# A change to a kernel

A Trainium2 kernel in raw Bass. Each change is traced through the code before it is run; then its result is given, and at the end why.

## The inputs

From the reference program:

~~~python
kernel_name = 'mk_seq_postln_d2_jaxref_r4_9a4b2d'
~~~

The reference program's inputs, by name, type and shape:

~~~text
L0_attn_x: float32 [2, 2048, 256]
L0_attn_rms1_w: float32 [256]
L0_attn_rms2_w: float32 [256]
L0_attn_in_proj_w: float32 [1024, 256]
L0_attn_conv_w: float32 [512, 4]
L0_attn_conv_b: float32 [512]
L0_attn_x_proj_w: float32 [48, 512]
L0_attn_dt_proj_w: float32 [512, 16]
L0_attn_dt_proj_b: float32 [512]
L0_attn_A_log: float32 [512, 16]
L0_attn_D_skip: float32 [512]
L0_attn_out_proj_w: float32 [256, 512]
L0_attn_fc1_w: float32 [512, 256]
L0_attn_fc1_b: float32 [512]
L0_attn_fc2_w: float32 [512, 512]
L0_attn_fc2_b: float32 [512]
L0_attn_fc3_w: float32 [256, 512]
L0_attn_fc3_b: float32 [256]
L0_ffn_Wr: float32 [256, 8]
L0_ffn_Wg: float32 [8, 256, 128]
L0_ffn_Wu: float32 [8, 256, 128]
L0_ffn_Wd: float32 [8, 128, 256]
L0_ffn_Sg: float32 [256, 256]
L0_ffn_Su: float32 [256, 256]
L0_ffn_Sd: float32 [256, 256]
L0_ffn_expert_bias: float32 [8]
L1_attn_Wq: float32 [256, 256]
L1_attn_Wk: float32 [256, 256]
L1_attn_Wv: float32 [256, 256]
L1_attn_Wo: float32 [256, 256]
L1_ffn_ln_g: float32 [256]
L1_ffn_ln_b: float32 [256]
L1_ffn_w_qkv_l: float32 [256, 1536]
L1_ffn_w_out_l: float32 [512, 256]
L1_ffn_null_q: float32 [256]
L1_ffn_rt_q: float32 [1, 256]
L1_ffn_rt_kv: float32 [1, 256]
L1_ffn_rms_g: float32 [256]
L1_ffn_w_q_h: float32 [256, 512]
L1_ffn_w_kv_h: float32 [256, 8, 128]
L1_ffn_null_kv: float32 [2, 8, 64]
L1_ffn_w_out_h: float32 [512, 256]
~~~

## The kernel

This version passes the check below. Parts that the changes do not touch are left out, as marked.

~~~python
import math
from contextlib import ExitStack
import concourse.bass as bass
from concourse import mybir
F32 = mybir.dt.float32
BF16 = mybir.dt.bfloat16
F32R = mybir.dt.float32r
I32 = mybir.dt.int32
U32 = mybir.dt.uint32
ALU = mybir.AluOpType
ACT = mybir.ActivationFunctionType
AXX = mybir.AxisListType.X
P = 128
# ... lines 14 to 18 left out
GT = 4
# ... lines 20 to 33 left out
    def chain(self, ins):
        self.then(ins)
        self.wait()
# ... lines 37 to 45 left out
    def sb(self, name, shape, dt=F32):
        return self.ctx.enter_context(self.nc.sbuf_tensor(f"{self.tag}_{name}", shape, dt))
# ... lines 48 to 84 left out
        A = Alloc(nc, ctx, "co")
# ... lines 86 to 109 left out
    st.chain(v.tensor_tensor(out=rest, in0=src, in1=dst[0:rows, :], op=ALU.subtract))
    st.then(v.tensor_copy(dst[32:32 + rows, :], rest))
    st.chain(v.tensor_copy(part, rest))
    st.chain(v.tensor_tensor(out=rest, in0=rest, in1=part, op=ALU.subtract))
# ... lines 114 to 116 left out
    st.chain(v.tensor_tensor(out=mv[:, :, 0], in0=mv[:, :, 0], in1=mv[:, :, 0], op=ALU.mult))
    st.chain(v.tensor_tensor(out=mv[:, :, 0], in0=mv[:, :, 0], in1=mv[:, :, 1], op=ALU.add))
    return v.tensor_scalar(mv[:, :, 1], mv[:, :, 0], RMS_EPS, None, ALU.add)
def mamba_phase(nc, X, K, I):
    with ExitStack() as ctx:
        A = Alloc(nc, ctx, "ma")
# ... lines 123 to 156 left out
        bank = [A.ps(f"bank{k}") for k in range(2)]
        S = {n: A.sem(n) for n in (
            "x_first", "x_rest", "w_in", "a_exp", "ln_one", "a_neg", "made", "diags", "front", "scan", "tail",
            "var1", "rstd1_done", "xs1_full", "turned1", "xT1_full", "halo", "u_proj", "u_out", "conv_done", "u_full", "dbc_done", "dbc_out",
            "bc_parts", "dt_raw", "ramp_out", "dt_abs", "ex_done", "w_done", "rest_done", "log_done",
            "dt_done", "wdt_done", "bc_ready", "b_spread", "c_spread", "decay_done", "c_copied", "drive_done", "scan_done", "read_done", "joined", "read_used",
            "gated", "mixed", "x1_full", "x1_added", "z_proj", "z_out", "var2", "rstd2_done", "xs2_full", "turned2", "xT2_full",
# ... lines 164 to 247 left out
        def _(pe):
# ... lines 249 to 347 left out
            def body(i, tail, front):
                def spread(n, rows, bank_, free, name):
# ... lines 350 to 419 left out
        def _(act):
# ... lines 421 to 427 left out
            def turned(name, gain, i):
                for hh in range(DH):
                    act.wait_ge(S["turned" + name], DH * i + hh + 1)
                    a.activation(xT[:, hh, :], bank[hh][:, :], ACT.Copy, scale=gain[:, hh:hh + 1]).then_inc(S[f"xT{name}_full"], 1)
            def projected(f):
                act.wait_ge(S["halo"], f + 1)
                for m in range(MB):
                    act.wait_ge(S["u_proj"], MB * f + m + 1)
                    a.activation(ubuf[:, m, CONV - 1:], bank[m % 2][:, :], ACT.Copy).then_inc(S["u_out"], 1)
# ... lines 437 to 458 left out
            def mixed(i, k):
                    act.wait_ge(S["mixed"], 2 * i + k + 1)
                    a.activation(xs[:, 2 * k:2 * k + 2, :], bank[k][:, :].rearrange("p (j d) -> p j d", d=D), ACT.Copy).then_inc(S["x1_full"], 1)
# ... lines 462 to 465 left out
            def rows_out(f):
                act.wait_ge(S["dbc_done"], f + 1)
                a.activation(dbc, bank[0][0:48, :], ACT.Copy).then_inc(S["dbc_out"], 1)
# ... lines 469 to 478 left out
            def body(i, tail, front):
# ... lines 480 to 485 left out
                def copies(n):
# ... lines 487 to 489 left out
                    a.activation(cs[n % 2][:, :], spread_c[:, :], ACT.Copy).then_inc(S["c_copied"], 1)
# ... lines 491 to 550 left out
        def _(dve):
# ... lines 552 to 682 left out
            for m in range(MB):
                v.tensor_scalar(diag_skip[:, m, :], K["ident"][:, :], skip[:, m:m + 1], None, ALU.mult).then_inc(S["diags"], 1)
# ... lines 685 to 702 left out
E = 8
# ... lines 704 to 706 left out
def moe_phase(nc, X, K, Wr, Wg, Wu, Wd, Sg, Su, Sd, expert_bias):
    with ExitStack() as ctx:
        A = Alloc(nc, ctx, "moe")
# ... lines 710 to 718 left out
        rank = A.sb("rank", [P, GT, E])
# ... lines 720 to 726 left out
        lg, spread = A.ps("lg"), A.ps("spread")
        sems = ("w_in", "ready", "xg_full", "turned", "xT_full", "logits", "routing", "splitting", "norming", "gap", "halves", "weights",
                "rwT_turned", "gated", "upped", "silued", "spreaded", "h_done", "out_done", "var", "rstd_done", "y_done", "tanh", "w_high", "w_split", "x_high", "x_split", "h_full", "h_high", "h_split", "h_rounded", "x_rounded", "w_rounded")
        S = {n: A.sem(n) for n in sems}
# ... lines 731 to 755 left out
        def _(pool):
# ... lines 757 to 759 left out
            def fetch(i):
                nc.gpsimd.tensor_copy(xg[:, :, :], X[:, bass.ds(i * GT, GT), :]).then_inc(S["xg_full"], 1)
# ... lines 762 to 791 left out
                        t = nc.tensor.transpose(gate[hh][:, j * P:(j + 1) * P], xg[:, j, hh * P:(hh + 1) * P], K["ident"][:, :])
# ... lines 793 to 819 left out
                            t = nc.tensor.transpose(spread[0:E, j * P:(j + 1) * P], rw[:, j, :], K["ident"][:, :])
# ... lines 821 to 853 left out
        def _(act):
            def turned(i):
                for hh in range(DH):
                    act.wait_ge(S["turned"], DH * i + hh + 1)
                    nc.scalar.activation(xT[:, hh, :], gate[hh][:, :], ACT.Copy).then_inc(S["xT_full"], 1)
# ... lines 859 to 869 left out
            def rounded(i, n):
                act.wait_ge(S["h_high"], UNITS * i + n + 1)
                nc.scalar.activation(h2[0][:, order[n], :], raw[:, n % 2, :], ACT.Copy).then_inc(S["h_rounded"], 1)
            def x_rounded(i):
                for hh in range(DH):
                    act.wait_ge(S["x_high"], DH * i + hh + 1)
                    nc.scalar.activation(x2[0][:, hh, :], xraw[:, hh, :], ACT.Copy).then_inc(S["x_rounded"], 1)
            nc.scalar.preload_act_table_set("silu_and_others")
            def weights_rounded(ks):
                for k in ks:
                    act.wait_ge(S["w_high"], k + 1)
                    nc.scalar.activation(PIECES[k][1], raw[:, k % 2, :], ACT.Copy).then_inc(S["w_rounded"], 1)
# ... lines 882 to 893 left out
        def _(dve):
            v = nc.vector
            def routing(i):
# ... lines 897 to 910 left out
                v.tensor_tensor(out=km[:, :], in0=m1[:, :], in1=m2[:, :], op=ALU.subtract).then_inc(S["gap"], 1)
# ... lines 912 to 918 left out
            def unit(i, n):
# ... lines 920 to 926 left out
                if u < E:
                    dve.wait_ge(S["spreaded"], E * i + u + 1)
                    v.tensor_tensor(out=now, in0=now, in1=spread[:, :], op=ALU.mult).then_inc(S["h_done"], 1)
# ... lines 930 to 954 left out
            def body(i, first_, last):
# ... lines 956 to 973 left out
                for b in range(2):
# ... lines 975 to 977 left out
                    v.tensor_tensor(out=y[:, 2 * b:2 * b + 2, :], in0=turn[b][:, :].rearrange("p (j d) -> p j d", d=D),
                                    in1=X[:, bass.ds(i * GT + 2 * b, 2), :], op=ALU.add).then_inc(S["y_done"], 1)
# ... lines 980 to 997 left out
HW = 512
HT = HW // P
# ... lines 1000 to 1002 left out
def banded_phase(nc, X, K, tag, W, heads, scale, shift, valid, norm=None, add=None, out=None):
# ... lines 1004 to 1014 left out
    with ExitStack() as ctx:
        A = Alloc(nc, ctx, tag)
# ... lines 1017 to 1031 left out
        nmax, sums, inv = ([A.sb(f"{n}{k}", [P, heads]) for k in range(2)] for n in ("nmax", "sums", "inv"))
# ... lines 1033 to 1038 left out
        bank = [A.ps(f"bank{k}") for k in range(8)]
        score, turned, outT = bank[0:4], bank[4:6], bank[6:8]
        S = {n: A.sem(n) for n in (
            "w_in", "made", "xs_full", "turned", "xT_full", "proj", "proj_out", "v_done", "v_out", "halo", "var", "rstd_done",
            "q_copied", "v_copied", "masked", "scored", "maxed", "exped", "inverted", "scaled", "prob_turned", "probT_full", "outT_done",
            "mixed_full", "out_done", "y_done", "x_done", "picks", "picked0", "picked1",
            "var1", "rstd1_done", "last", "kept", "stored", "started", "groups")}
# ... lines 1046 to 1058 left out
        MIX, PROJECT, ADD, WRITE = (1, 3, 4, 6) if twin else (1, 2, 2, 3)
# ... lines 1060 to 1074 left out
        def _(pool):
# ... lines 1076 to 1098 left out
            def prepare(b, cc, k, half=0):
# ... lines 1100 to 1103 left out
                if add:
                    g.tensor_copy(pick[k][:, :], add[1][:, bass.ds(c, 1)]).then_inc(S["picks"], 1)
# ... lines 1106 to 1117 left out
                g.tensor_copy(vs[k][:, :, :], V[:, bass.ds(cc, 2), :]).then_inc(S["v_copied"], 1)
            def gather(k):
                if add:
                    g.indirect_dma_start(out=picked[k][:, :], out_offset=None, in_=add[0],
                                         in_offset=bass.IndirectOffsetOnAxis(ap=pick[k][:, 0:1], axis=0)).then_inc(S[f"picked{k}"], 16)
# ... lines 1123 to 1147 left out
        def _(pe):
# ... lines 1149 to 1159 left out
            def scores(b, c, k, p, first=False):
                j = k * pairs + p
                n = b * CHUNKS + c
                pe.wait_ge(S["exped"], n * pairs + (0 if first else p - 3))
                if p == 0:
                    pe.wait_ge(S["q_copied"], n + 1)
                    pe.wait_ge(S["masked"], n + 1)
                t.matmul(score[j % 4][:, :], identb[:, :], mask[k][:, :].unsqueeze(1).to_broadcast([P, 2, KEYS]),
                         start=True, stop=False)
                for a in range(2):
                    ins = t.matmul(score[j % 4][:, a * KEYS:(a + 1) * KEYS], qs[k][:, head(p, a), :],
                                   KT[:, key_block(p, a), bass.ds(c * P, KEYS)], start=False, stop=(a == 1))
                ins.then_inc(S["scored"], 1)
# ... lines 1173 to 1185 left out
            def mixes(b, c, k, p):
                j = k * pairs + p
                n = b * CHUNKS + c
                pe.wait_ge(S["probT_full"], n * pairs + p + 1)
                if p == 0:
                    pe.wait_ge(S["y_done"], n - 1) if k else pe.wait_ge(S["y_done"], b * CHUNKS + before(c))
                    pe.wait_ge(S["v_copied"], n + 1)
                base, m = base_of(p), block_of(p, 0)
                for a in range(1 if twin else 2):
                    for kt in range(2):
                        h = p if twin else head(p, a)
                        ins = t.matmul(outT[k][base:base + rows, (m + a) * P:(m + a + (2 if twin else 1)) * P], vs[k][:, kt, h * rows:(h + 1) * rows],
                                       probT[j % 2][:, 2 * kt:2 * kt + 2, :].rearrange("p a q -> p (a q)") if twin else probT[j % 2][:, 2 * kt + a, :],
                                       start=(kt == 0), stop=(kt == 1), tile_position=(0, base))
                ins.then_inc(S["outT_done"], 1)
            before = lambda c: c - 1 if not isinstance(c, int) or c else 0
            def project(n, k):
                pe.wait_ge(S["mixed_full"], n + 1)
# ... lines 1204 to 1251 left out
        def _(act):
            a_ = nc.scalar
            act.wait_ge(S["w_in"], LOADED)
            act.wait_ge(S["made"], made_steps[0])
            def exps(n, k, p, first):
                j = k * pairs + p
                act.wait_ge(S["maxed"], n * pairs + p + 1)
# ... lines 1259 to 1262 left out
                for a in range(2):
                    h = head(p, a)
                    ins = a_.activation(prob[j % 4][:, a, :], score[j % 4][:, a * KEYS:(a + 1) * KEYS], ACT.Exp,
                                        bias=nmax[k][:, h:h + 1], accum_out=sums[k][:, h:h + 1])
                ins.then_inc(S["exped"], 1)
            def scales(n, k, p):
                act.wait_ge(S["inverted"], n * pairs + p + 1)
                for a in range(2):
                    h = head(p, a)
                    now = prob[(k * pairs + p) % 4][:, a, :]
                    ins = a_.activation(now, now, ACT.Copy, scale=inv[k][:, h:h + 1])
# ... lines 1274 to 1283 left out
            with act.Fori(0, BATCH) as b:
                with act.Fori(0, SGROUPS) as s:
# ... lines 1286 to 1288 left out
                    for hh in range(DH):
                        act.wait_ge(S["turned"], DH * i + hh + 1)
                        dst = xT[:, hh, halo:halo + GN]
                        if norm:
                            ins = a_.activation(dst, bank[hh][:, :], ACT.Identity, scale=gain[:, hh:hh + 1], bias=bias[:, hh:hh + 1])
                        else:
                            ins = a_.activation(dst, bank[hh][:, :], ACT.Copy)
                        ins.then_inc(S["xT_full"], 1)
                    for m in range(2 * KB):
                        act.wait_ge(S["proj"], 2 * KB * i + m + 1)
                        if m >= KB:
                            a_.activation(KT[:, m - KB, bass.ds(s * GN + shift, GN)], bank[2 + m % 2][:, :], ACT.Copy).then_inc(S["proj_out"], 1)
                        else:
                            a_.activation(QT[:, m, bass.ds(s * GN, GN)], bank[2 + m % 2][:, :], ACT.Copy).then_inc(S["proj_out"], 1)
                body(b, 0, True, False)
                with act.Fori(1, BODIES - 1) as c2:
# ... lines 1305 to 1309 left out
        def _(dve):
# ... lines 1311 to 1317 left out
            both = lambda p: slice(head(p, 0), head(p, 1) + 1, head(p, 1) - head(p, 0))
            def maxes(n, k, p, first=False):
# ... lines 1320 to 1324 left out
                v.tensor_reduce(nmax[k][:, hs], score[j % 4][:, :].rearrange("p (a j) -> p a j", j=KEYS), AXX, ALU.max,
                                negate=True).then_inc(S["maxed"], 1)
# ... lines 1327 to 1335 left out
            def invert(n, k, p):
                dve.wait_ge(S["exped"], n * pairs + p + 1)
                v.reciprocal(inv[k][:, both(p)], sums[k][:, both(p)]).then_inc(S["inverted"], 1)
                if not twin:
                    dve.wait_ge(S["inverted"], n * pairs + p + 1)
                    for a in range(2):
                        h = head(p, a)
                        now = prob[(k * pairs + p) % 4][:, a, :]
                        ins = v.tensor_scalar(now, now, inv[k][:, h:h + 1], None, ALU.mult)
                    ins.then_inc(S["scaled"], 1)
            def mix(n, k):
                dve.wait_ge(S["outT_done"], (n + 1) * pairs)
                blocks = outT[k][:, :].rearrange("p (m q) -> p m q", q=P)
                if not twin:
                    v.tensor_copy(mixed[:, :, :], blocks).then_inc(S["mixed_full"], 1)
                    return
                v.tensor_scalar(other[:, :, :], blocks[:, 1::2, :], keep[:, 1:2], None, ALU.mult).then_inc(S["last"], 1)
                dve.wait_ge(S["last"], n + 1)
                v.scalar_tensor_tensor(out=mixed[:, :, :], in0=blocks[:, 0::2, :], scalar=keep[:, 0:1], in1=other[:, :, :],
                                       op0=ALU.mult, op1=ALU.add).then_inc(S["mixed_full"], 1)
            ENDS = 4 if add else 3
            def adds(b, c, n, k):
                st = Steps(dve, S["started"], ENDS, n)
                xc = X[:, bass.ds(n, 1), :].rearrange("p a d -> p (a d)")
# ... lines 1360 to 1368 left out
            def writes(n):
                xc = X[:, bass.ds(n, 1), :].rearrange("p a d -> p (a d)")
                dve.wait_ge(S["rstd1_done"], n + 1)
                v.tensor_scalar(xc, y[:, :], mv1[:, 0, 0:1], rstd1[:, 0:1], ALU.subtract, ALU.mult).then_inc(S["x_done"], 1)
# ... lines 1373 to 1393 left out
            with dve.Fori(0, BATCH) as b:
                if halo:
                    v.memset(xT[:, :, 0:halo], 0.0).then_inc(S["halo"], 1)
                with dve.Fori(0, SGROUPS) as s:
# ... lines 1398 to 1400 left out
                    if norm:
                        xj = lambda j: X[:, bass.ds(i * GT + j, 1), :].rearrange("p a d -> p (a d)")
# ... lines 1403 to 1405 left out
                        for j in range(GT):
                            ins = v.tensor_scalar(xs[:, j, :], xj(j), mv[:, j, 0:1], rstd[:, j:j + 1], ALU.subtract, ALU.mult)
                    else:
                        ins = v.tensor_copy(xs[:, :, :], X[:, bass.ds(i * GT, GT), :])
                    ins.then_inc(S["xs_full"], 1)
                    for j in range(VGROUP):
                        dve.wait_ge(S["v_done"], b * VOUT + s * VGROUP + j + 1)
                        v.tensor_copy(V[:, bass.ds(s * GT + j * VB + (0 if halo else 1), VB), :],
# ... lines 1414 to 1424 left out
                with dve.Fori(1, BODIES - 1) as c2:
# ... lines 1426 to 1433 left out
        made.chain(g.affine_select(out=band[:, :], in_=band[:, :], compare_op=ALU.is_ge, fill=-BIG, base=-1,
                                   pattern=[[1, KEYS]], channel_multiplier=-1))
        made.chain(g.affine_select(out=band[:, :], in_=band[:, :], compare_op=ALU.is_ge, fill=-BIG, base=P,
                                   pattern=[[-1, KEYS]], channel_multiplier=1))
    W = {n: I["L1_attn_W" + n] for n in "qkvo"}
    banded_phase(nc, X, K, "sw", W, heads=16, scale=0.25, shift=P, valid=valid)
LH, DHD = 8, 64
NQ, NKV = 256, 512
QT_, KVT = NQ // P, NKV // P
K_EFF = [min(n * 9 / 8, SEQ) for n in (NQ, NKV)]
ITERS = 50
UNROLL = 7
DT = 8
BT = SEQ // P
PROBLEMS = 2 * BATCH
ROUTES = ((0, QT_), (1, QT_), (2, KVT), (3, KVT))
RANKED = BATCH * (QT_ + KVT)
# ... lines 1451 to 1456 stand in the diff
    with ExitStack() as ctx:
        A = Alloc(nc, ctx, "ro")
        rt = A.sb("rt", [P, 2, D])
        prod = [A.sb(f"prod{k}", [P, DT, D]) for k in range(2)]
        s, d, ex = A.sb("s", [P, PROBLEMS, T]), A.sb("d", [P, PROBLEMS, T]), A.sb("ex", [P, PROBLEMS, T])
# ... lines 1462 to 1464 left out
        ones, before = A.sb("ones", [P, P]), A.sb("before", [P, P])
        kneg = A.sb("kneg", [P, PROBLEMS, 4])
        base = A.sb("base", [P, PROBLEMS, T])
        go_on = A.sb("go_on", [P, PROBLEMS, T])
        iota, ptok = A.sb("iota", [P, NKV]), A.sb("ptok", [P, 1])
        score, key = A.sb("score", [P, PROBLEMS, T]), A.sb("key", [P, PROBLEMS, T])
        digit = A.sb("digit", [P, 4], U32)
        cand, kept, cut = A.sb("cand", [P, PROBLEMS, 4]), A.sb("kept", [P, PROBLEMS, 4]), A.sb("cut", [P, PROBLEMS])
        less = A.sb("less", [P, PROBLEMS * 4, T])
        lt, eq, sel, incl, rank = (A.sb(n, [P, PROBLEMS, T]) for n in ("lt", "eq", "sel", "incl", "rank"))
# ... lines 1475 to 1481 stand in the diff
        S = {n: A.sem(n) for n in ("loaded", "weighed", "summed_up", "spilled", "made", "dve", "maxed", "max_turned", "max_diag", "max_spread", "shifted", "exped",
                                   "summed", "totalled", "logged", "low", "scored", "counted", "tallied", "flagged", "placed", "ties",
                                   "chosen", "vals_full", "hot_full", "hot_used", "listed", "rows_full", "gathered")}
        xd = R["xd"]
        block = ctx.enter_context(nc.Block())
# ... lines 1487 to 1496 left out
        def _(pool):
# ... lines 1498 to 1504 left out
            for r in range(2):
                half = slice(r * BATCH, (r + 1) * BATCH)
                made.then(g.memset(kneg[:, half, :], -(NQ, NKV)[r] / P))
# ... lines 1508 to 1515 left out
            made.chain(g.iota(iota[:, :], pattern=[[1, NKV]], base=0, channel_multiplier=0, allow_small_or_imprecise_dtypes=True))
            made.chain(g.iota(ptok[:, :], pattern=[[0, 1]], base=0, channel_multiplier=1, allow_small_or_imprecise_dtypes=True))
            for q in range(PROBLEMS):
                made.chain(g.tensor_copy(vals[:, q, :, 3], ptok[:, :].to_broadcast([P, T])))
                made.chain(g.iota(vals[:, q, :, 4], pattern=[[P, T]], base=q % BATCH * SEQ, channel_multiplier=0,
# ... lines 1521 to 1523 left out
            for q, blocks in ROUTES:
                for blk in range(blocks):
                    n = SLOT(q, blk)
                    pool.wait_ge(S["rows_full"], PROBLEMS)
                    g.indirect_dma_start(out=R["x"][:, n, :], out_offset=None, in_=xd,
                                         in_offset=bass.IndirectOffsetOnAxis(ap=rows[:, n:n + 1], axis=0)).then_inc(S["gathered"], 16)
            pool.wait_ge(S["gathered"], 16 * RANKED)
        @block.tensor
        def _(pe):
            t = nc.tensor
            pe.wait_ge(S["made"], made_steps[0])
            pe.wait_ge(S["maxed"], 1)
            t.transpose(small[0:PROBLEMS, 0:P], part[:, :], K["ident"][:, :]).then_inc(S["max_turned"], 1)
            pe.wait_ge(S["max_diag"], 1)
            t.matmul(small[:, 0:PROBLEMS], ones[0:PROBLEMS, :], diag[:, :], start=True, stop=True).then_inc(S["max_spread"], 1)
            with pe.Fori(0, (ITERS - 1) // UNROLL) as i7:
# ... lines 1540 to 1543 left out
            with pe.Fori(0, DIGITS // UNROLL) as i7:
                for u in range(UNROLL):
                    pe.wait_ge(S["counted"], i7 * UNROLL + u + 1)
                    t.matmul(small[:, 0:4 * PROBLEMS], ones[:, :], count[:, :], start=True, stop=False)
                    t.matmul(small[:, 0:4 * PROBLEMS], ones[:, :], flat(kneg), start=False, stop=True).then_inc(S["tallied"], 1)
            pe.wait_ge(S["flagged"], 1)
            t.matmul(small[:, 0:PROBLEMS], ones[:, :], part[:, :], start=True, stop=False)
            t.matmul(small[:, 0:PROBLEMS], ones[:, :], kneg[:, :, 0], start=False, stop=True)
            for k, flags in ((1, eq), (2, sel)):
                pe.wait_ge(S["flagged"], k)
                t.matmul(tri[:, 0:PROBLEMS * T], before[:, :], flat(flags), start=True, stop=True)
                t.matmul(tot[:, 0:PROBLEMS * T], ones[:, :], flat(flags), start=True, stop=True).then_inc(S["placed"], 1)
            pe.wait_ge(S["vals_full"], 1)
            for q, blocks in ROUTES:
                for blk in range(blocks):
# ... lines 1559 to 1572 stand in the diff
                ins.then_inc(S["listed"], 1)
        @block.scalar
        def _(act):
            a_ = nc.scalar
            a_.preload_act_table_set("natural_log_exp_and_others")
            tiles = s[:, :, :].rearrange("p (r b) t -> p r (b t)", r=2)
            with act.Fori(0, TILES // DT) as i:
                act.wait_ge(S["weighed"], i + 1)
                for j in range(DT):
                    ins = a_.activation(prod[1][:, j, :], prod[1][:, j, :], ACT.Copy, accum_out=tiles[:, 1, bass.ds(i * DT + j, 1)])
                ins.then_inc(S["summed_up"], 1)
            with act.Fori(0, (ITERS - 1) // UNROLL) as i7:
                for u in range(UNROLL):
                    i = i7 * UNROLL + u
                    act.wait_ge(S["shifted"], i + 1)
                    a_.activation(ex[:, :, :], d[:, :, :], ACT.Exp).then_inc(S["exped"], 1)
                    act.wait_ge(S["totalled"], i + 1)
                    a_.activation(lnt[:, :], totals[:, 0:PROBLEMS], ACT.Ln).then_inc(S["logged"], 1)
            act.wait_ge(S["low"], 1)
            a_.activation(score[:, :, :], d[:, :, :], ACT.Exp).then_inc(S["scored"], 1)
        @block.vector
        def _(dve):
            v = nc.vector
            tt = v.tensor_tensor
            wide = lambda a: over(a[:, :], T)
# ... lines 1598 to 1600 left out
            with dve.Fori(0, TILES // DT) as i:
                st = Steps(dve, S["dve"], 2, i)
                xg = X[:, bass.ds(i * DT, DT), :]
# ... lines 1604 to 1606 left out
                st.chain(v.tensor_reduce(tiles[:, 0, bass.ds(i * DT, DT)], prod[0][:, :, :], AXX, ALU.add))
# ... lines 1608 to 1610 left out
            v.tensor_reduce(part[:, :], s[:, :, :], AXX, ALU.max).then_inc(S["maxed"], 1)
# ... lines 1612 to 1614 left out
            st.chain(v.tensor_reduce(top[:, :], small[0:PROBLEMS, 0:P], AXX, ALU.max))
            v.tensor_scalar(diag[:, :], K["ident"][0:PROBLEMS, 0:PROBLEMS], top[:, 0:1], None, ALU.mult).then_inc(S["max_diag"], 1)
            dve.wait_ge(S["max_spread"], 1)
            st.then(tt(out=s[:, :, :], in0=s[:, :, :], in1=over(small[:, 0:PROBLEMS], T), op=ALU.subtract))
            st.chain(tt(out=na[:, :], in0=first[:, :], in1=small[:, 0:PROBLEMS], op=ALU.subtract))
            start = st.base + st.n
            with dve.Fori(0, (ITERS - 1) // UNROLL) as i7:
                for u in range(UNROLL):
# ... lines 1623 to 1627 left out
                    tt(out=d[:, :, :], in0=d[:, :, :], in1=wide(m), op=ALU.subtract).then_inc(S["shifted"], 1)
                    st.then(tt(out=mk[:, :], in0=m[:, :], in1=logk[:, :], op=ALU.subtract))
# ... lines 1630 to 1637 left out
            st.chain(tt(out=s[:, :, :], in0=s[:, :, :], in1=wide(na), op=ALU.subtract))
# ... lines 1639 to 1643 left out
            with dve.Fori(0, DIGITS // UNROLL) as i7:
                for u in range(UNROLL):
# ... lines 1646 to 1650 left out
                    for c in range(4):
                        ins = tt(out=less[:, c * PROBLEMS:(c + 1) * PROBLEMS, :], in0=key[:, :, :], in1=over(cand[:, :, c], T), op=ALU.is_lt)
# ... lines 1653 to 1657 left out
                    st.chain(v.scalar_tensor_tensor(out=kept[:, :, :], in0=small[:, 0:4 * PROBLEMS].rearrange("p (q c) -> p q c", c=4),
# ... lines 1659 to 1666 left out
            def places():
                st.chain(v.tensor_tensor_scan(flat(incl), flat(go_on), tot[:, 0:PROBLEMS * T], 0.0, ALU.mult, ALU.add))
                st.chain(tt(out=flat(rank), in0=flat(incl), in1=tot[:, 0:PROBLEMS * T], op=ALU.subtract))
                st.chain(tt(out=flat(rank), in0=flat(rank), in1=tri[:, 0:PROBLEMS * T], op=ALU.add))
            dve.wait_ge(S["placed"], 1)
            places()
            st.chain(tt(out=rank[:, :, :], in0=rank[:, :, :], in1=over(small[:, 0:PROBLEMS], T), op=ALU.add))
            st.chain(v.scalar_tensor_tensor(out=sel[:, :, :], in0=rank[:, :, :], scalar=0.0, in1=eq[:, :, :], op0=ALU.is_lt, op1=ALU.mult))
# ... lines 1675 to 1678 left out
            for k in range(3):
                ins = v.tensor_copy(vals[:, :, :, k], d[:, :, :])
                if k < 2:
                    st.chain(ins)
                    st.chain(tt(out=d[:, :, :], in0=d[:, :, :], in1=vals[:, :, :, k], op=ALU.subtract))
# ... lines 1684 to 1686 left out
            places()
            nq = slice(0, BATCH)
            st.chain(tt(out=incl[:, nq, :], in0=rank[:, nq, :], in1=base[:, nq, :], op=ALU.add))
            st.chain(tt(out=incl[:, nq, :], in0=incl[:, nq, :], in1=sel[:, nq, :], op=ALU.mult))
            st.then(v.tensor_scalar(R["pick"][:, :], incl[:, nq, :].rearrange("p b t -> p (b t)"), float(BATCH * NQ), None, ALU.add))
# ... lines 1692 to 1703 stand in the diff
                for blk in range(blocks):
                    n = SLOT(q, blk)
                    st.then(v.tensor_reduce(R["score"][:, n:n + 1], acc[blk][:, 8 * q:8 * q + 3], AXX, ALU.add))
                    with nc.allow_low_precision(reason="whole numbers"):
                        ins = v.tensor_reduce(rows[:, n:n + 1], acc[blk][:, 8 * q + 3:8 * q + 5], AXX, ALU.add)
                ins.then_inc(S["rows_full"], 1)
def heavy_block(nc, X, K, I, R):
    w = lambda n: I["L1_ffn_" + n]
    RT = QT_ + KVT
    with ExitStack() as ctx:
        A = Alloc(nc, ctx, "he")
        wq, wk, wv = (A.sb(n, [P, DH, HW]) for n in ("wq", "wk", "wv"))
        wo, gain = A.sb("wo", [P, HT, D]), A.sb("gain", [P, DH])
        nkey, nval = A.sb("nkey", [P, HT, 2]), A.sb("nval", [LH, HW])
        expand = A.sb("expand", [LH, HT, P])
# ... lines 1719 to 1721 left out
        qT, kvT = A.sb("qT", [P, DH, NQ]), A.sb("kvT", [P, DH, NKV])
        Q, KK, V = A.sb("Q", [P, HT, NQ]), A.sb("K", [P, HT, NKV]), A.sb("V", [P, KVT, HW])
        prob = [A.sb(f"prob{k}", [P, NKV]) for k in range(3)]
        probT = [A.sb(f"probT{k}", [P, KVT, P]) for k in range(2)]
        nsim, nmax, sums, nprob, inv = (A.sb(n, [P, LH]) for n in ("nsim", "nmax", "sums", "nprob", "inv"))
        nprobT, invT = A.sb("nprobT", [LH, P]), A.sb("invT", [LH, P])
        invs, mixed = A.sb("invs", [P, HT, P]), A.sb("mixed", [P, HT, P])
        y = [A.sb(f"y{k}", [P, D]) for k in range(QT_)]
        bank = [A.ps(f"bank{k}") for k in range(8)]
        score, turned, outT, nullT, small = bank[0:3], bank[3:5], bank[5], bank[6], bank[7]
        S = {n: A.sem(n) for n in (
            "w_in", "zeroed", "made", "dve", "var", "rstd_done", "xs_full", "turned", "xT_full", "q_done", "q_out", "k_done", "k_out", "v_done",
            "v_out", "null_scored", "null_out", "scored", "maxed", "exped", "prob_turned", "probT_full", "outT_done", "null_shift",
            "null_exped", "inv_done", "nprob_turned", "nprobT_full", "inv_turned", "invT_full", "null_mixed", "invs_used", "spread", "invs_full",
            "mixed_full", "out_done", "y_full", "stored")}
        block = ctx.enter_context(nc.Block())
        w_kv = w("w_kv_h").rearrange("(h p) e c -> p h e c", p=P)
        heads_of = lambda a: a[:, :, :].rearrange("p h (e c) -> p h e c", c=DHD)
        loads = [(wq[:, :, :], w("w_q_h").rearrange("(h p) e -> p h e", p=P))]
        loads += [(heads_of(wk)[:, hh], w_kv[:, hh, :, 0:DHD]) for hh in range(DH)]
        loads += [(heads_of(wv)[:, hh], w_kv[:, hh, :, DHD:]) for hh in range(DH)]
        loads += [(wo[:, :, :], w("w_out_h").rearrange("(h p) e -> p h e", p=P)),
                  (gain[:, :], w("rms_g").rearrange("(h p) -> p h", p=P))]
        loads += [(nkey[DHD * a:DHD * (a + 1), :, a], w("null_kv")[0].rearrange("(m a) d -> a d m", a=2)[a]) for a in range(2)]
        loads += [(nval[h:h + 1, h * DHD:(h + 1) * DHD], w("null_kv")[1, h:h + 1, :]) for h in range(LH)]
# ... lines 1747 to 1749 left out
        def _(sp):
# ... lines 1751 to 1755 left out
            with sp.Fori(0, BATCH) as b:
                for k in range(QT_):
                    sp.wait_ge(S["y_full"], b * QT_ + k + 1)
                    sp.dma_start(R["out"][bass.ds(b * NQ + k * P, P), :], y[k][:, :]).then_inc(S["stored"], 16)
            sp.wait_ge(S["stored"], 16 * BATCH * QT_)
        @block.gpsimd
        def _(pool):
            g = nc.gpsimd
            g.memset(nkey[:, :, :], 0.0).then_inc(S["zeroed"], 1)
            g.memset(nval[:, :], 0.0).then_inc(S["zeroed"], 1)
# ... lines 1766 to 1774 left out
            with pool.Fori(0, BATCH) as b:
# ... lines 1776 to 1778 left out
        def _(pe):
# ... lines 1780 to 1782 left out
            with pe.Fori(0, BATCH) as b:
                pe.wait_ge(S["xs_full"], b + 1)
                for hh in range(DH):
                    for j in range(QT_):
                        t.transpose(bank[2][:, hh * NQ + j * P:hh * NQ + (j + 1) * P], xs[:, j, hh * P:(hh + 1) * P], K["ident"][:, :])
                    for j in range(KVT):
                        ins = t.transpose(bank[hh][:, j * P:(j + 1) * P], xs[:, QT_ + j, hh * P:(hh + 1) * P], K["ident"][:, :])
                    ins.then_inc(S["turned"], 1)
                pe.wait_ge(S["xT_full"], 2 * DH * (b + 1))
                for m in range(HT):
# ... lines 1793 to 1797 left out
                for m in range(HT):
                    if m >= 2:
                        pe.wait_ge(S["k_out"], HT * b + m - 1)
# ... lines 1801 to 1806 left out
                    for hh in range(DH):
                        ins = t.matmul(bank[j % 2][:, :], kvT[:, hh, j * P:(j + 1) * P], wv[:, hh, :], start=(hh == 0), stop=(hh == DH - 1))
                    ins.then_inc(S["v_done"], 1)
                pe.wait_ge(S["q_out"], QT_ * (b + 1))
                pe.wait_ge(S["k_out"], HT * (b + 1))
                pe.wait_ge(S["v_out"], KVT * (b + 1))
# ... lines 1813 to 1819 stand in the diff
                        t.matmul(score[h % 3][:, :], Q[base:base + DHD, m, tokens], KK[base:base + DHD, m, :], start=True, stop=True,
                                 tile_position=(base, 0)).then_inc(S["scored"], 1)
                    def turns(h):
                        pe.wait_ge(S["exped"], c * LH + h + 1)
                        if h >= 2:
                            pe.wait_ge(S["probT_full"], c * LH + h - 1)
                        for kt in range(KVT):
                            ins = t.transpose(turned[h % 2][:, kt * P:(kt + 1) * P], prob[h % 3][:, kt * P:(kt + 1) * P], K["ident"][:, :])
                        ins.then_inc(S["prob_turned"], 1)
                    def mixes(h):
                        pe.wait_ge(S["probT_full"], c * LH + h + 1)
                        m, base = h // 2, h % 2 * DHD
                        for kt in range(KVT):
# ... lines 1833 to 1865 stand in the diff
                    ins.then_inc(S["out_done"], 1)
        @block.scalar
        def _(act):
            a_ = nc.scalar
            act.wait_ge(S["w_in"], LOADED)
            with act.Fori(0, BATCH) as b:
                for hh in range(DH):
                    act.wait_ge(S["turned"], DH * b + hh + 1)
                    a_.activation(kvT[:, hh, :], bank[hh][:, :], ACT.Copy, scale=gain[:, hh:hh + 1]).then_inc(S["xT_full"], 1)
                for hh in range(DH):
                    a_.activation(qT[:, hh, :], bank[2][:, hh * NQ:(hh + 1) * NQ], ACT.Copy, scale=gain[:, hh:hh + 1]).then_inc(S["xT_full"], 1)
                for n in range(2):
                    act.wait_ge(S["q_done"], 2 * b + n + 1)
                    a_.activation(Q[:, 2 * n:2 * n + 2, :], bank[3 + n][:, :].rearrange("p (m q) -> p m q", m=2), ACT.Copy,
                                  scale=DHD ** -0.5).then_inc(S["q_out"], 1)
                for m in range(HT):
                    act.wait_ge(S["k_done"], HT * b + m + 1)
                    a_.activation(KK[:, m, :], bank[5 + m % 2][:, :], ACT.Copy).then_inc(S["k_out"], 1)
                for k in range(QT_):
                    c = b * QT_ + k
                    for h in range(LH):
                        act.wait_ge(S["maxed"], c * LH + h + 1)
                        if h >= 3:
                            act.wait_ge(S["prob_turned"], c * LH + h - 2)
                        a_.activation(prob[h % 3][:, :], score[h % 3][:, :], ACT.Exp, bias=nmax[:, h:h + 1],
                                      accum_out=sums[:, h:h + 1]).then_inc(S["exped"], 1)
                    act.wait_ge(S["null_shift"], c + 1)
                    a_.activation(nprob[:, :], nprob[:, :], ACT.Exp).then_inc(S["null_exped"], 1)
# ... lines 1894 to 1900 stand in the diff
        def _(dve):
            v = nc.vector
            with dve.Fori(0, BATCH) as b:
                st = Steps(dve, S["dve"], 2 * RT + 3 + QT_ * (LH + 2), b)
                row = lambda j: R["x"][:, bass.ds(b * RT + j, 1), :].rearrange("p a d -> p (a d)")
# ... lines 1906 to 1913 left out
                for j in range(KVT):
                    dve.wait_ge(S["v_done"], KVT * b + j + 1)
                    v.tensor_scalar(V[:, j, :], bank[j % 2][:, :], R["score"][:, bass.ds(b * RT + QT_ + j, 1)], None,
                                    ALU.mult).then_inc(S["v_out"], 1)
                for k in range(QT_):
                    c = b * QT_ + k
                    dve.wait_ge(S["null_scored"], c + 1)
                    v.tensor_scalar(nsim[:, :], small[:, 0:LH], -1.0, None, ALU.mult).then_inc(S["null_out"], 1)
                    def maxes(h):
                        dve.wait_ge(S["scored"], c * LH + h + 1)
                        st.chain(v.tensor_reduce(nmax[:, h:h + 1], score[h % 3][:, :], AXX, ALU.max, negate=True))
                        if h == 0:
                            dve.wait_ge(S["null_out"], c + 1)
                        v.tensor_tensor(out=nmax[:, h:h + 1], in0=nmax[:, h:h + 1], in1=nsim[:, h:h + 1], op=ALU.min).then_inc(S["maxed"], 1)
                    maxes(0)
                    maxes(1)
# ... lines 1930 to 1944 stand in the diff
                    st.chain(v.tensor_tensor(out=mixed[:, :, :], in0=both(outT), in1=invs[:, :, :], op=ALU.mult))
                    dve.wait_ge(S["null_mixed"], c + 1)
                    v.tensor_tensor(out=invs[:, :, :], in0=both(nullT), in1=invs[:, :, :], op=ALU.mult).then_inc(S["invs_used"], 1)
                    dve.wait_ge(S["invs_used"], c + 1)
                    v.tensor_tensor(out=mixed[:, :, :], in0=mixed[:, :, :], in1=invs[:, :, :], op=ALU.add).then_inc(S["mixed_full"], 1)
                    dve.wait_ge(S["stored"], 16 * QT_ * b)
                    dve.wait_ge(S["out_done"], c + 1)
                    v.tensor_scalar(y[k][:, :], small[:, 0:D], R["score"][:, bass.ds(b * RT + k, 1)], None, ALU.mult).then_inc(S["y_full"], 1)
                st.close()
def routed_phase(nc, X, K, I, out):
# ... lines 1955 to 1959 left out
    with ExitStack() as ctx:
        R = {"xd": nc.dram_tensor("x_rows", (TOK, D), F32).ap(), "out": nc.dram_tensor("heavy_rows", (BATCH * NQ + 1, D), F32).ap(),
             "pick": ctx.enter_context(nc.sbuf_tensor("pick", [P, TILES], U32))}
        with ExitStack() as inner:
            R["x"] = inner.enter_context(nc.sbuf_tensor("routed_x", [P, RANKED, D], F32))
            R["score"] = inner.enter_context(nc.sbuf_tensor("routed_score", [P, RANKED], F32))
# ... lines 1966 to 1969 left out
        banded_phase(nc, X, K, "li", W, heads=LH, scale=DHD ** -0.5, shift=P // 2, valid=valid, norm=(w("ln_g"), w("ln_b")),
                     add=(R["out"], R["pick"]), out=out)
def lay_out(inputs, np):
    a = {k: np.asarray(v) for k, v in inputs.items()}
    for name in ("L0_attn_in_proj_w", "L0_attn_x_proj_w", "L0_attn_dt_proj_w", "L0_attn_out_proj_w", "L0_attn_fc1_w",
                 "L0_attn_fc2_w", "L0_attn_fc3_w", "L1_attn_Wq", "L1_attn_Wk", "L1_attn_Wv", "L1_attn_Wo"):
        a[name] = a[name].T
    a["L0_attn_x_proj_w"] = np.concatenate([a["L0_attn_x_proj_w"][:, RANK:], a["L0_attn_x_proj_w"][:, :RANK]], axis=1)
    return a
def program(nc, A, out):
    with ExitStack() as ctx:
        X = ctx.enter_context(nc.sbuf_tensor("X", [P, TILES, D], F32))
        K = {"ident": ctx.enter_context(nc.sbuf_tensor("ident", [P, P], F32)),
# ... lines 1983 to 2003 left out
~~~

## The check

Each version is built for the chip and then run in the instruction-level simulator with its race detector on. The run must end, and the outputs must be finite and agree with the reference within bounds. A version can fail by a data race, a semaphore race, a deadlock, NaN or inf, wrong values, a read of memory that it has not written, or a refusal by the build. The simulator fills memory that was never written with NaN and refuses most reads of bytes that still belong to an earlier tile.

## Change 1, to the kernel above

~~~diff
--- before.py
+++ after.py
@@ -1451,6 +1451,7 @@
 SLOT = lambda q, blk: q % BATCH * (QT_ + KVT) + (QT_ if q >= BATCH else 0) + blk
 KEY_SCALE, KEY_LOW = 2.0 ** -38, 2.0 ** -63
 KEY_HIGH = 2.0 ** -31 * (1 - 2.0 ** -24)
+HOT, ROWS = 4, 8
 DIGITS = 14
 def route_block(nc, X, K, I, R):
     T = BT
@@ -1475,7 +1476,7 @@
         count = A.sb("count", [P, PROBLEMS * 4])
         vals = A.sb("vals", [P, PROBLEMS, T, 5], BF16)
         zeros = A.sb("zeros", [P, P], BF16)
-        hot = [A.sb(f"hot{k}", [P, NKV], BF16) for k in range(2)]
+        hot = [A.sb(f"hot{k}", [P, NKV], BF16) for k in range(HOT)]
         rows = A.sb("rows", [P, RANKED], U32)
         small, totals, tri, tot = (A.ps(n) for n in ("small", "totals", "tri", "tot"))
         acc = [A.ps(f"acc{k}") for k in range(KVT)]
@@ -1559,14 +1560,14 @@
                     t.matmul(acc[blk][:, 8 * q:8 * q + 5], zeros[:, :], vals[:, q, 0, :], start=True, stop=False)
                 if q == 0:
                     ins = t.matmul(acc[KVT - 1][:, 0:5], zeros[:, :], vals[:, 0, 0, :], start=True, stop=True)
-                    ins.then_inc(S["hot_used"], 1)
-                with pe.Fori(0, T // 4) as t4:
-                    for t_ in range(4):
-                        k = t_ % 2
-                        pe.wait_ge(S["hot_full"], q * T + t4 * 4 + t_ + 1)
+                    ins.then_inc(S["hot_used"], HOT)
+                with pe.Fori(0, T // ROWS) as t8:
+                    for t_ in range(ROWS):
+                        k = t_ % HOT
+                        pe.wait_ge(S["hot_full"], q * T + t8 * ROWS + t_ + 1)
                         for blk in range(blocks):
                             ins = t.matmul(acc[blk][:, 8 * q:8 * q + 5], hot[k][:, blk * P:(blk + 1) * P],
-                                           vals[:, q, bass.ds(t4 * 4 + t_, 1), :].rearrange("p a c -> p (a c)"), start=False, stop=False)
+                                           vals[:, q, bass.ds(t8 * ROWS + t_, 1), :].rearrange("p a c -> p (a c)"), start=False, stop=False)
                         ins.then_inc(S["hot_used"], 1)
                 for blk in range(blocks):
                     ins = t.matmul(acc[blk][:, 8 * q:8 * q + 5], zeros[:, :], vals[:, q, 0, :], start=False, stop=True)
@@ -1692,12 +1693,12 @@
             st.chain(v.scalar_tensor_tensor(out=rank[:, :, :], in0=rank[:, :, :], scalar=1.0, in1=sel[:, :, :], op0=ALU.add, op1=ALU.mult))
             st.chain(v.tensor_scalar(rank[:, :, :], rank[:, :, :], -1.0, None, ALU.add))
             for q, blocks in ROUTES:
-                with dve.Fori(0, T // 4) as t4:
-                    for t_ in range(4):
-                        k = t_ % 2
-                        n = q * T + t4 * 4 + t_
-                        dve.wait_ge(S["hot_used"], n)
-                        v.tensor_scalar(hot[k][:, 0:blocks * P], iota[:, 0:blocks * P], rank[:, q, bass.ds(t4 * 4 + t_, 1)], None,
+                with dve.Fori(0, T // ROWS) as t8:
+                    for t_ in range(ROWS):
+                        k = t_ % HOT
+                        n = q * T + t8 * ROWS + t_
+                        dve.wait_ge(S["hot_used"], n + 1)
+                        v.tensor_scalar(hot[k][:, 0:blocks * P], iota[:, 0:blocks * P], rank[:, q, bass.ds(t8 * ROWS + t_, 1)], None,
                                         ALU.is_equal).then_inc(S["hot_full"], 1)
             dve.wait_ge(S["listed"], PROBLEMS)
             for q, blocks in ROUTES:
@@ -1813,7 +1814,8 @@
                 for k in range(QT_):
                     c = b * QT_ + k
                     tokens = slice(k * P, (k + 1) * P)
-                    def scores(h):
+                    def scores(h, ahead=0):
+                        tokens = slice((k + ahead) * P, (k + ahead + 1) * P)
                         if h >= 3:
                             pe.wait_ge(S["exped"], c * LH + h - 2)
                         m, base = h // 2, h % 2 * DHD
@@ -1833,33 +1835,36 @@
                             ins = t.matmul(outT[base:base + DHD, m * P:(m + 1) * P], V[:, kt, h * DHD:(h + 1) * DHD], probT[h % 2][:, kt, :],
                                            start=(kt == 0), stop=(kt == KVT - 1), tile_position=(0, base))
                         ins.then_inc(S["outT_done"], 1)
-                    if k:
-                        pe.wait_ge(S["mixed_full"], c)
+                    if k == 0:
+                        scores(0)
+                        scores(1)
+                    else:
                         pe.wait_ge(S["y_full"], c)
                     for m in range(HT):
                         ins = t.matmul(small[:, 2 * m:2 * m + 2], Q[:, m, tokens], nkey[:, m, :], start=True, stop=True)
                     ins.then_inc(S["null_scored"], 1)
-                    scores(0)
-                    scores(1)
                     for h in range(LH):
                         if h + 2 < LH:
                             scores(h + 2)
                         turns(h)
                         if h >= 1:
                             mixes(h - 1)
-                    mixes(LH - 1)
                     pe.wait_ge(S["null_exped"], c + 1)
                     t.transpose(small[0:LH, 0:P], nprob[:, :], K["ident"][:, :]).then_inc(S["nprob_turned"], 1)
+                    pe.wait_ge(S["inv_done"], c + 1)
+                    t.transpose(small[0:LH, P:2 * P], inv[:, :], K["ident"][:, :]).then_inc(S["inv_turned"], 1)
+                    mixes(LH - 1)
                     pe.wait_ge(S["nprobT_full"], c + 1)
-                    for m in range(HT):
-                        ins = t.matmul(nullT[:, m * P:(m + 1) * P], nval[:, m * P:(m + 1) * P], nprobT[:, :], start=True, stop=True)
-                    ins.then_inc(S["null_mixed"], 1)
-                    pe.wait_ge(S["inv_done"], c + 1)
-                    t.transpose(small[0:LH, 0:P], inv[:, :], K["ident"][:, :]).then_inc(S["inv_turned"], 1)
                     pe.wait_ge(S["invT_full"], c + 1)
                     for m in range(HT):
                         ins = t.matmul(small[:, m * P:(m + 1) * P], expand[:, m, :], invT[:, :], start=True, stop=True)
                     ins.then_inc(S["spread"], 1)
+                    for m in range(HT):
+                        ins = t.matmul(nullT[:, m * P:(m + 1) * P], nval[:, m * P:(m + 1) * P], nprobT[:, :], start=True, stop=True)
+                    ins.then_inc(S["null_mixed"], 1)
+                    if k + 1 < QT_:
+                        scores(0, 1)
+                        scores(1, 1)
                     pe.wait_ge(S["mixed_full"], c + 1)
                     for m in range(HT):
                         ins = t.matmul(small[:, 0:D], mixed[:, m, :], wo[:, m, :], start=(m == 0), stop=(m == HT - 1))
@@ -1894,7 +1899,7 @@
                     act.wait_ge(S["nprob_turned"], c + 1)
                     a_.activation(nprobT[:, :], small[0:LH, 0:P], ACT.Copy).then_inc(S["nprobT_full"], 1)
                     act.wait_ge(S["inv_turned"], c + 1)
-                    a_.activation(invT[:, :], small[0:LH, 0:P], ACT.Copy).then_inc(S["invT_full"], 1)
+                    a_.activation(invT[:, :], small[0:LH, P:2 * P], ACT.Copy).then_inc(S["invT_full"], 1)
                     act.wait_ge(S["spread"], c + 1)
                     a_.activation(invs[:, :, :], small[:, :].rearrange("p (m q) -> p m q", q=P), ACT.Copy).then_inc(S["invs_full"], 1)
         @block.vector
@@ -1930,15 +1935,17 @@
                     for h in range(LH):
                         if h + 2 < LH:
                             maxes(h + 2)
+                        if h == LH - 2:
+                            dve.wait_ge(S["maxed"], (c + 1) * LH)
+                            v.tensor_tensor(out=nprob[:, :], in0=nmax[:, :], in1=nsim[:, :], op=ALU.subtract).then_inc(S["null_shift"], 1)
+                        if h == LH - 1:
+                            dve.wait_ge(S["null_exped"], c + 1)
+                            st.chain(v.tensor_tensor(out=sums[:, :], in0=sums[:, :], in1=nprob[:, :], op=ALU.add))
+                            v.reciprocal(inv[:, :], sums[:, :]).then_inc(S["inv_done"], 1)
                         dve.wait_ge(S["prob_turned"], c * LH + h + 1)
                         if h >= 2:
                             dve.wait_ge(S["outT_done"], c * LH + h - 1)
                         v.tensor_copy(probT[h % 2][:, :, :], turned[h % 2][:, :].rearrange("p (n q) -> p n q", q=P)).then_inc(S["probT_full"], 1)
-                    dve.wait_ge(S["maxed"], (c + 1) * LH)
-                    v.tensor_tensor(out=nprob[:, :], in0=nmax[:, :], in1=nsim[:, :], op=ALU.subtract).then_inc(S["null_shift"], 1)
-                    dve.wait_ge(S["null_exped"], c + 1)
-                    st.chain(v.tensor_tensor(out=sums[:, :], in0=sums[:, :], in1=nprob[:, :], op=ALU.add))
-                    v.reciprocal(inv[:, :], sums[:, :]).then_inc(S["inv_done"], 1)
                     dve.wait_ge(S["outT_done"], (c + 1) * LH)
                     dve.wait_ge(S["invs_full"], c + 1)
                     both = lambda a: a[:, :].rearrange("p (m q) -> p m q", q=P)
~~~

### Trace

1. The diff, in order.
 - New constants `HOT, ROWS = 4, 8`.
 - `hot` grows from 2 to 4 buffers of `[P, NKV]` BF16.
 - PE route loop: `hot_used` gets HOT at once, slots are `t_ % HOT`, the body is unrolled by 8.
 - DVE route loop: same unroll, wait becomes `n + 1`.
 - Heavy PE: `scores` takes `ahead`; the `mixed_full` wait at the top goes; `scores(0)` and `scores(1)` move; the `inv` transpose goes to `small[0:LH, P:2 * P]` and moves up; `nullT` matmuls move down; two scores are issued early.
 - Heavy ACT: `invT` is read from `small[0:LH, P:2 * P]`.
 - Heavy DVE: the `nprob`, `sums` and `inv` work moves into the head loop at h = 6 and h = 7.

2. Does slot reuse in `hot` hold? The dummy matmul adds 4 and each consumed tile adds 1. Tile n uses slot n % 4, whose last reader is tile n-4, after which the count is 4 + (n-3) = n+1. DVE waits for `n + 1`. Trips: n=0 waits 1, n=3 waits 4, both met by the first 4; n=4 waits 5, tile 0 consumed; n=9 waits 10, tile 5 consumed. The last n of a q carries into the next through `q * T`, and a multiple of 8 keeps slot numbering aligned on both sides. The counts match exactly.

3. Can the new n=0 wait lock up? The dummy matmul follows `vals_full` ≥ 1. DVE supplies `flagged` 2 and PE supplies `placed` 2 without needing `hot_full`. The `vals_full` increment is in left-out lines between the vals copies and the placing code, which the diff does not alter. PE needs no hot tile before its dummy. T itself is in left-out lines, so divisibility by 8 cannot be formed here. `hot` grows by 2 x 512 x 2 = 2048 bytes per partition, a small growth.

4. Is the increment of 4 on a matmul legal? The Trainium skill lists compute increments as 1, with 16 for DMA; it states no refusal of 4. The increment comes from one matmul instruction, not a DMA, so no partial value appears. Nothing printed makes this a failure.

5. Early scores. At the end of k=0, `scores(0, 1)` writes bank 0 and `scores(1, 1)` writes bank 1 with no wait of their own, since h < 3. Who last read them? Bank 0 held head 6 and bank 1 head 7. `turns(6)` and `turns(7)` waited for `exped` c*8+7 and c*8+8, and each exp waited for `maxed`, which follows the reduce. All readers are done. `tokens` becomes 128:256 of the 256 in `Q`. `scored` reaches 8(c+1)+2, just what `maxes(0)` and `maxes(1)` of the next c want. For k=1, `k + 1 < QT_` is false, so no extra scores. In k=1, `scores(2)` writes bank 2, last read by head 5, also finished.

6. At k=0 `scores(0)` now precedes the null scores. Banks 0 and 1 held V products; `v_out` KVT*(b+1) was waited for just above. At k=1 the removed `mixed_full` c is covered: the previous trip waited for the same number, and `y_full` c is later on DVE. That same wait protects `small`, `nullT` and `outT`.

7. Does the moved DVE work deadlock? At h=6 it waits for `maxed` 8(c+1); `maxes(7)` ran at h=5. ACT reaches the null exp after exp 7, which needs `prob_turned` c*8+5, head 4. DVE has already copied what `mixes` needs for that. At h=7 DVE waits for `null_exped`, then adds and makes `inv_done`, before copying probT of head 7. PE waits for `inv_done` before `mixes(7)`, and DVE's head 7 copy needs only `prob_turned` 8 and `outT_done` c*8+6, head 5, both issued earlier. No cycle. `sums` is complete, as the null exp follows all eight exps on ACT. The number of `st.chain` calls is unchanged.

8. The `small` bank between the two transposes. PE now issues:
 - wait `null_exped`, transpose `nprob` into `small[0:LH, 0:P]`, inc `nprob_turned`;
 - wait `inv_done`, transpose `inv` into `small[0:LH, P:2 * P]`.
 ACT waits `nprob_turned` and reads `small[0:LH, 0:P]`, then increments `nprobT_full`.
 Is the ACT read ordered before the second PE write? The old code had `pe.wait_ge(S["nprobT_full"], c + 1)` ahead of the `inv` transpose. That wait now stands after `mixes(LH - 1)`. Could `inv_done` carry the order? Its DVE chain needs only `null_exped`, which ACT increments before the `nprobT` copy. DVE never waits for `nprob_turned` or `nprobT_full` here. So nothing orders the two.

9. The bytes differ: columns 0:128 against 128:256. Both lie in one 2 KiB bank, as 256 fp32 columns are 1 KiB, and on partitions 0-7, one quadrant. The Trainium skill's PSUM page says a TensorE write and a ScalarE read of the same bank and quadrant at once raise a collision even with disjoint columns, and that guards must be by bank and quadrant. At c=0, `inv_done` can well be 1 before PE has finished `mixes(6)`, since DVE runs add and reciprocal straight after the head 6 copy. Then the second transpose follows the first directly, as ACT wakes on `nprob_turned`. The overlap is plausible in every c, so the suspicion stands as a bank conflict.

10. Remaining uses of `small`. The `expand` matmuls cover all 512 columns, after `nprobT_full` and `invT_full`, so both ACT reads are over. ACT reads `inv` at P:2P after `inv_turned`, with no PE write to `small` in flight. The output matmul waits for `mixed_full`, which follows `invs_full`. `nullT` after `spread` is read only after `null_mixed`. These all close; values would be right if timing were kind.

11. Forecast: the route change and the early scores look sound. The one fault met is step 8's: PE writing bank 7 for `inv` beside ACT's read for `nprobT`, unordered, same bank and quadrant. It would show as a bank conflict in the race detector at the first c; only a detector that looks at bytes alone would let it through.

Verdict before the run: it fails with a data race (chance of passing: 30 in 100).

### Result

The version failed with a data race.

~~~text
PsumBankConflict: PSUM bank conflict (core 0): Activation READ(he_bank7) and the earlier PE WRITE(he_bank7) both use PSUM bank 7, partitions 0-31, and nothing orders them: the earlier instruction is PE instruction #6620 and engine Activation is only synchronized with PE instructions through #6619.
Prior Instruction I-9456 :  PE Matmult wait:S[he_inv_done]>=R[PE_tmp_9451] out=[dt.float32@he_bank7_set+128:[[512, 8], [1, 128]]] in=[dt.float32@ident_set:[[128, 128], [1, 128]], dt.float32@he_inv_set:[[8, 128], [1, 8]]] start_tensor_calc=True stop_tensor_calc=True is_transpose=True tile_size=(128, 32) tile_position=(0, 0)  update:S[he_inv_turned]++1
Current Instruction I-9706 : ACT Activation wait:S[he_nprob_turned]>=R[Activation_tmp_9632] out=[dt.float32@he_nprobT_set:[[128, 8], [1, 128]]] in=[dt.float32@he_bank7_set:[[512, 8], [1, 128]], 0, 1, 0] func=ActivationFunctionType.Copy  update:S[he_nprobT_full]++1
~~~

## Trying a fix

Step 8 found this fault. PE #6620, I-9456, writes `inv` to columns 128:256 of he_bank7; Activation I-9706 reads the bank for `nprobT`, and is synchronized with PE only through #6619. Moving the `inv` transpose above the `nprobT_full` wait exposed it; a repair must order that read before the write.

~~~diff
--- before.py
+++ after.py
@@ -1852,8 +1852,8 @@
                     pe.wait_ge(S["null_exped"], c + 1)
                     t.transpose(small[0:LH, 0:P], nprob[:, :], K["ident"][:, :]).then_inc(S["nprob_turned"], 1)
+                    pe.wait_ge(S["nprobT_full"], c + 1)
                     pe.wait_ge(S["inv_done"], c + 1)
                     t.transpose(small[0:LH, P:2 * P], inv[:, :], K["ident"][:, :]).then_inc(S["inv_turned"], 1)
                     mixes(LH - 1)
-                    pe.wait_ge(S["nprobT_full"], c + 1)
                     pe.wait_ge(S["invT_full"], c + 1)
                     for m in range(HT):
~~~

`nprobT_full` rises when the ACT copy ends, so PE then writes `small` with that read over. ACT needs only `nprob_turned` for the copy, which PE issues before the wait, so no cycle forms. Counts and space stay the same. The later `nullT` and `expand` matmuls remain behind the wait in PE order. The remaining risk is a fault hidden behind this one, in the early scores or in left-out lines; on the printed code those orders close. Chance of passing: 88 in 100.

The patched version passed the check.

The run confirms that ordering ACT's `nprobT` read before the second transpose clears the conflict, and no second fault showed; the patched version was not run on a chip. The patch cures the fault. It gives up the overlap of that copy with the `inv` transpose and, as `mixes(LH - 1)` now also stands behind the wait, with those matmuls. Placing the transposed `inv` in bank 6 (`nullT`) would likely keep the overlap; no run tried it. So a repair need not order that read before the write, as the text before the patch said: the two may also be put in different banks.

## Why change 1 failed

The deciding rule is on the Trainium skill's PSUM page: two engines' accesses to PSUM must be kept apart by bank and quadrant, so disjoint columns give no protection. Before the change, `pe.wait_ge(S["nprobT_full"], c + 1)` stood ahead of the `inv` transpose and ordered ACT's read before it. On a chip the page gives PSUM_COLLISION and mostly wrong read data for such an overlap (this kernel on a chip: not run).

The trace in hindsight. The forecast was right. Step 8 decided it, by tracing `inv_done` back to `null_exped` and finding that the ACT read is not on that path; step 9 added the bank rule. One remark in step 3 is false: T is not in left-out lines, since `T = BT` and `BT = SEQ // P` are printed; only SEQ is left out. The forecast does not rest on it, but step 2's slot alignment and the trip count of the unrolled loops do rest on SEQ. Step 4 left the increment of 4 open; the patched version keeps it, so build and simulator accept it, with nothing settled for a chip. The same pass supports the early scores of step 5 and the lock-up checks of steps 3 and 7. Step 11 guessed the first c; the message does not give the trip.

To carry over. When a PE write to PSUM is moved ahead of a wait, check that every ACT or DVE access, read or write, to that bank and quadrant is still ordered with it; disjoint columns do not help.
